# A change to a kernel

A Trainium2 kernel in raw Bass. Each change is traced through the code before it is run; then its result is given, and at the end why.

## The inputs

From the reference program:

~~~python
kernel_name = 'mk_adj_preln_d2_adj_r2_9f16a1'
~~~

The reference program's inputs, by name, type and shape:

~~~text
x: float32 [2048, 512]
adj: float32 [2048, 2048]
L0_gnn_W_seq: float32 [512, 512]
L0_gnn_a1: float32 [32]
L0_gnn_a2: float32 [32]
L0_gnn_W_out: float32 [512, 512]
L0_gnn_b_out: float32 [512]
L1_gnn_W_q: float32 [512, 512]
L1_gnn_b_q: float32 [512]
L1_gnn_W_k: float32 [512, 512]
L1_gnn_b_k: float32 [512]
L1_gnn_W_v: float32 [512, 512]
L1_gnn_b_v: float32 [512]
~~~

## The kernel

This version passes the check below. Parts that the changes do not touch are left out, as marked.

~~~python
from contextlib import ExitStack
import concourse.bass as bass
from concourse import mybir
ALU = mybir.AluOpType
ACT = mybir.ActivationFunctionType
AX_X = mybir.AxisListType.X
F32 = mybir.dt.float32
I32 = mybir.dt.int32
U32 = mybir.dt.uint32
BF16 = mybir.dt.bfloat16
P = 128
N = 2048
D = 512
T = N // P
C = D // P
H = 16
DH = D // H
SX = D + 2 * H
# ... lines 19 to 21 left out
SCALE = float(D) ** -0.5
AR = 4
XR = 6
SG = D + H
TOP = 8
SLOT_TILES = [15, 11, 6, 3, 2, 1, 1, 1]
LONE_RANK = 13 * P + P // 2
FIRST_TILE = 11
ORDER = [(k + FIRST_TILE) % T for k in range(T)]
SLOTS = [sum(n > t for n in SLOT_TILES) for t in ORDER]
FIRST_SLOT = [sum(SLOTS[:k]) for k in range(T + 1)]
# ... lines 33 to 39 stand in the diff
LONE = T - LONE_RANK // P
# ... lines 41 to 56 stand in the diff
SHARED = max(2 * T * 3 * W2 + T * LONE * P + H * LONE * W2, RING * SG + 3 * D)
PAY = TOP + 2 + H
CAPS = [N + 1.0] + [float(P * SLOT_TILES[TOP - 1 - c]) for c in range(1, TOP)]
MASKS = 5 + TOP
FAR = 1e30
LIMIT = 1e4
def build(nc, x, adj, w_seq_d, a1_d, a2_d, w_out_d, b_out_d, wq_d, bq_d, wk_d, bk_d, wv_d, bv_d, out):
    ctx = ExitStack()
    with ctx:
        def sb(name, shape, dt=F32, stack=ctx):
            return stack.enter_context(nc.sbuf_tensor(name, shape, dt))
        def sem(name):
            return ctx.enter_context(nc.semaphore(name))
        psum = ctx.enter_context(nc.psum_tensor("psum", [P, 8, 512], F32))
        bank = [psum[:, i, :] for i in range(8)]
        s2t_dram = nc.dram_tensor("s2t_dram", [H, N], F32, kind="Internal").ap()
        seq_dram = nc.dram_tensor("seq_dram", [N, SG], F32, kind="Internal").ap()
        record_dram = nc.dram_tensor("record_dram", [N, PAY], U32, kind="Internal").ap()
        h1_dram = nc.dram_tensor("h1_dram", [N, D], F32, kind="Internal").ap()
        ident = sb("ident", [P, P])
        ones = sb("ones", [P, 512])
        w_seq = sb("w_seq", [P, C, SX])
        w_out = sb("w_out", [P, C, D])
        w_qk = sb("w_qk", [P, C, DX])
        wv_t = sb("wv_t", [P, C, D])
        bout_bc = sb("bout_bc", [P, D])
        bv_bc = sb("bv_bc", [P, D])
        a_bc = sb("a_bc", [P, 2, DH])
# ... lines 85 to 97 stand in the diff
        neg_s2 = sb("neg_s2", [P, T, H])
        flag = sb("flag", [1, 1], I32)
        slot_no = sb("slot_no", [P, TOP])
        seq_all = sb("seq_all", [P, T, SX])
        stats = sb("stats", [P, XR, 6])
        mv = sb("mv", [P, XR, 2])
        gate = sb("gate", [P, 1])
        power = sb("power", [P, 1])
        veps = sb("veps", [P, XR])
        rstd = sb("rstd", [P, XR])
        nmr = sb("nmr", [P, XR])
        h_t = sb("h_t", [P, 2, D])
        hT = sb("hT", [P, 2, D])
        x_loaded = [sem(f"x_loaded{b}") for b in range(XR)]
        adj_loaded = [sem(f"adj_loaded{b}") for b in range(AR)]
        wseq_loaded, a_loaded, w2_loaded, vec_loaded = (sem(k) for k in "wseq_loaded a_loaded w2_loaded vec_loaded".split())
        id_set, const_ready, masks_ready, before_set = (sem(k) for k in "id_set const_ready masks_ready before_set".split())
        wa_ready, wa_step, u_ready = (sem(k) for k in "wa_ready wa_step u_ready".split())
        var_ready, rstd_ready, ln_ready, h_done, tr_done, hT_done, mm_done, seq_copied = (
            sem(k) for k in "var_ready rstd_ready ln_ready h_done tr_done hT_done mm_done seq_copied".split())
        adj_squared, adj_searched, seq_stored = (sem(k) for k in "adj_squared adj_searched seq_stored".split())
        dve_step, act_step = sem("dve_step"), sem("act_step")
        hot_ready, count_mm, count_ready, place_mm, rank_ready, rec_stored, tab_loaded = (
            sem(k) for k in "hot_ready count_mm count_ready place_mm rank_ready rec_stored tab_loaded".split())
        max_ready, max_tr, diag_ready, max_mm, bad_ready, bad_mm, shift_ready = (
            sem(k) for k in "max_ready max_tr diag_ready max_mm bad_ready bad_mm shift_ready".split())
        exp_done, two_ready, tot_mm, own_ready, tot_bc, head_set, rows_set, ub_ready = (
            sem(k) for k in "exp_done two_ready tot_mm own_ready tot_bc head_set rows_set ub_ready".split())
        rep_ready, setup_mm, setup_copied = (sem(k) for k in "rep_ready setup_mm setup_copied".split())
        first = ctx.enter_context(ExitStack())
        x_ring = sb("x_ring", [P, XR, D], stack=first)
        adj_ring = sb("adj_ring", [P, AR, N], stack=first)
        squares = sb("squares", [P, N], BF16, stack=first)
        w_q = sb("w_q", [P, C, D], stack=first)
        w_k = sb("w_k", [P, C, DX], stack=first)
# ... lines 133 to 138 stand in the diff
        classes = sb("classes", [P, TOP, T], stack=first)
        hot = sb("hot", [P, TOP, T], BF16, stack=first)
        count_b = sb("count_b", [P, 1], BF16, stack=first)
        place = sb("place", [P, TOP, T], stack=first)
        rank_f = sb("rank_f", [P, T], stack=first)
        deg = sb("deg", [P, T], stack=first)
        deg_c = sb("deg_c", [P, T], stack=first)
        bad = sb("bad", [P, 5], stack=first)
        tmp = sb("tmp", [P, T, 2 * H], stack=first)
        caps = sb("caps", [P, TOP], stack=first)
        over = sb("over", [P, TOP], stack=first)
        max_h = sb("max_h", [P, H], stack=first)
        max_t = sb("max_t", [H, 1], stack=first)
        diag = sb("diag", [H, H], stack=first)
        shift = sb("shift", [P, T, H], stack=first)
        d_two = sb("d_two", [P, T - SIGNS, 2, H], stack=first)
# ... lines 155 to 160 left out
        with block:
            @block.sync
            def _(sp):
# ... lines 164 to 192 left out
                sp.dma_start(tab[:, 0:T - FIRST_TILE, :], ranked[:, FIRST_TILE:T, :]).then_inc(tab_loaded, 16)
                sp.dma_start(tab[:, T - FIRST_TILE:T, :], ranked[:, 0:FIRST_TILE, :]).then_inc(tab_loaded, 16)
                sp.wait_ge(tab_loaded, 32)
            @block.gpsimd
            def _(pool):
                pool.memset(ones[:, :], 1.0).then_inc(const_ready, 1)
                pool.memset(ident[:, :], 0.0).then_inc(id_set, 1)
                pool.memset(power[:, :], -0.5).then_inc(id_set, 1)
# ... lines 201 to 207 left out
                def product(k):
                    pool.tensor_tensor(
                        wa_tmp[:, :, :].rearrange("p c (h d) -> p c h d", d=DH),
                        w_seq[:, :, 0:D].rearrange("p c (h d) -> p c h d", d=DH),
                        a_bc[:, k, :].unsqueeze(1).unsqueeze(1).to_broadcast([P, C, H, DH]), ALU.mult).then_inc(wa_step, 1)
                def store(t):
                    pool.wait_ge(seq_copied, t + 1)
                    pool.dma_start(seq_dram[t * P:(t + 1) * P, :], seq_all[:, t, 0:SG]).then_inc(seq_stored, 16)
# ... lines 216 to 233 left out
                pool.iota(record[:, :, TOP], pattern=[[P, T]], base=0, channel_multiplier=1).then_inc(masks_ready, 1)
                pool.memset(bias_rows[:, :, :], 0.0).then_inc(rows_set, 1)
                pool.memset(ones_b[:, :], 1.0).then_inc(rows_set, 1)
# ... lines 237 to 258 left out
                for t in range(T):
                    pool.indirect_dma_start(record_dram[:, :], bass.IndirectOffsetOnAxis(rank[:, t:t + 1], 0),
                                            record[:, t, :], None).then_inc(rec_stored, 16)
                pool.wait_ge(seq_stored, T * 16)
            @block.scalar
            def _(act):
                act.dma_start(w_seq[:, :, 0:D], w_seq_d.rearrange("(c p) n -> p c n", p=P)).then_inc(wseq_loaded, 16)
# ... lines 266 to 271 left out
                def norm(t):
# ... lines 273 to 275 left out
                    act.activation(h_t[:, t % 2, :], x_ring[:, t % XR, :], ACT.Relu, bias=nmr[:, t % XR:t % XR + 1],
                                   scale=rstd[:, t % XR:t % XR + 1]).then_inc(h_done, 1)
# ... lines 278 to 295 left out
                for t in range(T):
# ... lines 297 to 300 left out
                    if t == 4:
                        act.wait_ge(before_set, 2)
                        act.activation(before_b[:, :], before[:, :], ACT.Copy).then_inc(u_ready, 1)
# ... lines 304 to 316 left out
                for m in range(C):
                    act.wait_ge(setup_mm, m + 1)
                    act.activation(w_qk[:, m, 0:HALF], bank[2 * (m % 3)][:, 0:HALF], ACT.Copy)
                    act.activation(w_qk[:, m, HALF:DX], bank[2 * (m % 3) + 1][:, 0:DX - HALF], ACT.Copy).then_inc(setup_copied, 1)
                act.wait_ge(shift_ready, 1)
                act.activation(bd[:, :, 0, :], shift[:, :, :], ACT.Exp)
                act.activation(bd[:, :, 1, :], shift[:, :, :], ACT.Exp, scale=ALPHA).then_inc(exp_done, 1)
                for m in range(C):
                    act.wait_ge(setup_mm, C + m + 1)
                    act.activation(wv_t[:, m, :], bank[2 + m], ACT.Copy).then_inc(setup_copied, 1)
                act.wait_ge(setup_mm, 2 * C + 1)
                act.activation(u_bias_bc[:, 0:HALF], bank[0][:, 0:HALF], ACT.Copy)
                act.activation(u_bias_bc[:, HALF:DX], bank[1][:, 0:DX - HALF], ACT.Copy).then_inc(ub_ready, 1)
# ... lines 330 to 334 left out
            def _(dve):
                n = [0]
                def step(ins):
                    n[0] += 1
                    ins.then_inc(dve_step, 1)
                    dve.wait_ge(dve_step, n[0])
# ... lines 341 to 361 left out
                for t in range(T):
# ... lines 363 to 369 left out
                    dve.max_index(near[:, t, 1, :].bitcast(U32), near[:, t, 0, :], adj_ring[:, b, :]).then_inc(adj_searched, 1)
# ... lines 371 to 389 left out
                dve.tensor_copy(rank[:, :], rank_f[:, :]).then_inc(rank_ready, 1)
                dve.tensor_reduce(max_h[:, :], seq_all[:, :, D:D + H].rearrange("p t h -> p h t"), AX_X, ALU.max).then_inc(max_ready, 1)
# ... lines 392 to 408 left out
                dve.tensor_scalar(diag[:, :], ident[0:H, 0:H], max_t[:, :], None, ALU.mult).then_inc(diag_ready, 1)
# ... lines 410 to 413 left out
                dve.tensor_tensor(shift[:, :, :], seq_all[:, :, D:D + H], s2_max[:, :].unsqueeze(1).to_broadcast([P, T, H]),
                                  ALU.subtract).then_inc(shift_ready, 1)
                dve.tensor_scalar(neg_s2[:, :, :], seq_all[:, :, D:D + H], -1.0, None, ALU.mult)
# ... lines 417 to 420 left out
                step(dve.tensor_reduce(bd_sum[:, 1, :, :], d_two[:, :, :, :].rearrange("p t k h -> p k h t"), AX_X, ALU.add))
                dve.tensor_tensor(bd_sum[:, 2, :, :], bd_sum[:, 0, :, :], bd_sum[:, 1, :, :], ALU.add).then_inc(two_ready, 1)
                def rows_of(i, b, n):
                    high = b.bitcast(BF16).rearrange("p (n two) -> p n two", two=2)[:, :, 1]
                    rest = bias_rest[:, 0:n]
                    rest_high = rest.bitcast(BF16).rearrange("p (n two) -> p n two", two=2)[:, :, 1]
                    step(dve.tensor_tensor(rest, b, high, ALU.subtract))
                    dve.tensor_copy(bias_rows[0:1, i, 0:n], high[0:1, :])
                    dve.tensor_copy(bias_rows[32:33, i, 0:n], rest_high[32:33, :])
                    step(dve.tensor_tensor(bias_rows[64:65, i, 0:n], rest[64:65, :], rest_high[64:65, :], ALU.subtract))
# ... lines 431 to 436 stand in the diff
                dve.wait_ge(head_set, 7)
                dve.tensor_tensor(tot_own[:, :, :], bank[2][0:2 * H, :].rearrange("p (h d) -> p h d", d=DH),
                                  own_head[:, :, :], ALU.mult).then_inc(own_ready, 1)
            @block.tensor
            def _(pe):
                def transposes(t):
                    pe.wait_ge(h_done, t + 1)
                    if t >= 2:
                        pe.wait_ge(hT_done, t - 1)
                    for c in range(C):
                        last = pe.transpose(bank[t % 2][:, c * P:(c + 1) * P], h_t[:, t % 2, c * P:(c + 1) * P], ident[:, :])
                    last.then_inc(tr_done, 1)
                def products(t):
                    pe.wait_ge(hT_done, t + 1)
                    if t >= 2:
                        pe.wait_ge(seq_copied, t - 1)
                    for c in range(C):
                        for i in range(2):
                            last = pe.matmul(bank[2 + 2 * (t % 2) + i][:, 0:SX // 2], hT[:, t % 2, c * P:(c + 1) * P],
                                             w_seq[:, c, i * (SX // 2):(i + 1) * (SX // 2)], start=(c == 0), stop=(c == C - 1))
                    last.then_inc(mm_done, 1)
# ... lines 458 to 473 left out
                pe.matmul(bank[7][:, 0:P], count_b[:, :].to_broadcast([P, P]), before_b[:, :], start=False, stop=True).then_inc(place_mm, 1)
# ... lines 475 to 478 left out
                for m in range(C):
                    if m == 2:
                        pe.wait_ge(max_ready, 1)
                        pe.transpose(bank[6][0:H, P:2 * P], max_h[:, :], ident[:, :]).then_inc(max_tr, 1)
# ... lines 483 to 491 left out
                pe.matmul(bank[7][:, 256:256 + H], ones[0:H, 0:P], diag[:, :]).then_inc(max_mm, 1)
                pe.matmul(bank[6][:, 1:2], ones[:, 0:P], bad[:, 0:1]).then_inc(bad_mm, 1)
# ... lines 494 to 510 left out
                for j in range(SIGNS, T):
                    last = pe.matmul(bank[2][0:2 * H, :], d_two[:, j - SIGNS, :, :].rearrange("p k h -> p (k h)"), seq_all[:, j, 0:D],
# ... lines 513 to 515 left out
                pe.matmul(bank[3][:, 0:2 * H], ones[:, 0:P], bd_sum[:, 2, :, :].rearrange("p k h -> p (k h)")).then_inc(tot_bc, 1)
                pe.wait_ge(own_ready, 1)
                pe.wait_ge(head_set, 7)
                for k in range(2):
                    pe.matmul(bank[4 + k], halves[:, k, :], tot_own[:, :, :].rearrange("p h d -> p (h d)")).then_inc(tot_bc, 1)
        first.close()
        sparse = nc.values_load(flag[0:1, 0:1], min_val=0, max_val=1)
        with nc.If(sparse == 1):
            sparse_layers(nc, dict(locals()))
        with nc.Else():
# ... lines 526 to 534 stand in the diff
            return stack.enter_context(nc.sbuf_tensor("s_" + name, shape, dt))
        def sem(name):
            return ctx.enter_context(nc.semaphore("s_" + name))
        def chain(eng, s):
            n = [0]
            def step(ins):
                n[0] += 1
                ins.then_inc(s, 1)
                eng.wait_ge(s, n[0])
            return step
        own = tab[:, :, TOP:TOP + 1]
        s1_rank = tab[:, :, TOP + 2:].bitcast(F32)
        degree = tab[:, :, TOP + 1].bitcast(F32)
        x1 = sb("x1", [P, T, D])
        lone = sb("lone", [P, LONE, D])
        valid = sb("valid", [P, T, TOP])
        pen = sb("pen", [P, T, TOP])
        has = sb("has", [P, T])
        has_not = sb("has_not", [P, T])
        others = sb("others", [P, T])
        a_fac = sb("a_fac", [P, LONE, H])
        c_fac = sb("c_fac", [P, LONE, H])
        x_got = sem("x_got")
        s1_tr, s1_copied, prep_step, fac_ready, fac_exp = (sem(k) for k in "s1_tr s1_copied prep_step fac_ready fac_exp".split())
        bc_done, sign_done, twos_done, pad_set, r1_done, r2_done, mm_done, evac_done = (
            sem(k) for k in "bc_done sign_done twos_done pad_set r1_done r2_done mm_done evac_done".split())
# ... lines 561 to 587 left out
        u_all = seq_all
# ... lines 589 to 600 left out
        got0 = [sem(f"got0_{t}") for t in range(T)]
        got1 = [sem(f"got1_{t}") for t in range(T)]
        sc_ready, sc_exp, hid_ready, hid_tr, hidT_done, proj_done, elu_exp, x1_ready, var_ready, rstd_ready, ln_ready, h1_done = (
            sem(k) for k in "sc_ready sc_exp hid_ready hid_tr hidT_done proj_done elu_exp x1_ready var_ready rstd_ready ln_ready h1_done".split())
        h1_tr, h1T_done, u_done, u_copied, elu_in, summed, lone_done = (
            sem(k) for k in "h1_tr h1T_done u_done u_copied elu_in summed lone_done".split())
        h1_stored = [sem(f"h1_stored{i}") for i in range(2)]
# ... lines 608 to 612 left out
        with block:
            @block.vector
            def _(dve):
# ... lines 616 to 618 left out
                def split_two(n):
# ... lines 620 to 626 left out
                    dve.tensor_tensor(split[i][:, :, 1, :], split[i][:, :, 0, :], top_half(split[i][:, :, 0, :]),
                                      ALU.subtract).then_inc(r1_done, 1)
# ... lines 629 to 654 left out
                def scores(g):
                    t0, n = GROUPS[g]
                    K, o = SLOTS[t0], FIRST_SLOT[t0]
                    seg = sc[:, o:o + n * K, :].rearrange("p (n k) h -> p n k h", k=K)
                    for t in range(t0, t0 + n):
                        dve.wait_ge(got0[t], 16 * K)
                    lo = G(t0) if n == 1 else (early[:, o:o + n * K, :] if o < EARLY else
                                               late[:, (o - EARLY) % RING:(o - EARLY) % RING + n * K, :])
                    s1 = s1_rank[:, t0:t0 + n, :].unsqueeze(2).to_broadcast([P, n, K, H])
                    step(dve.tensor_tensor(seg, lo[:, :, D:SG].rearrange("p (n k) h -> p n k h", k=K), s1, ALU.add))
                    step(dve.scalar_tensor_tensor(seg, seg, ALPHA, seg, ALU.mult, ALU.max))
                    step(dve.tensor_tensor(seg, seg, pen[:, t0:t0 + n, 0:K].unsqueeze(3).to_broadcast([P, n, K, H]), ALU.add))
                    step(dve.tensor_reduce(top[:, t0:t0 + n, :], seg.rearrange("p n k h -> p n h k"), AX_X, ALU.max))
                    dve.tensor_tensor(seg, seg, top[:, t0:t0 + n, :].unsqueeze(2).to_broadcast([P, n, K, H]),
                                      ALU.subtract).then_inc(sc_ready, 1)
                def normalise(g):
                    t0, n = GROUPS[g]
                    K, o = SLOTS[t0], FIRST_SLOT[t0]
                    seg = sc[:, o:o + n * K, :].rearrange("p (n k) h -> p n k h", k=K)
                    dve.wait_ge(sc_exp, g + 1)
                    step(dve.tensor_reduce(top[:, t0:t0 + n, :], seg.rearrange("p n k h -> p n h k"), AX_X, ALU.add))
                    step(dve.reciprocal(top[:, t0:t0 + n, :], top[:, t0:t0 + n, :]))
                    step(dve.tensor_tensor(seg, seg, top[:, t0:t0 + n, :].unsqueeze(2).to_broadcast([P, n, K, H]), ALU.mult))
                def aggregate(t):
                    hb, K, o = hid[t % 4], SLOTS[t], FIRST_SLOT[t]
                    if t >= 4:
                        dve.wait_ge(hid_tr, t - 3)
                    if not K:
                        dve.tensor_copy(hb, lone[:, t - LONE0, :]).then_inc(hid_ready, 1)
                        return
                    rows = G(t)[:, :, 0:D].rearrange("p k (h d) -> p k h d", h=H)
                    w = sc[:, o:o + K, :].unsqueeze(3).to_broadcast([P, K, H, DH])
                    if K == 1:
                        last = dve.tensor_tensor(hb.rearrange("p (h d) -> p h d", h=H), rows[:, 0, :, :], w[:, 0, :, :], ALU.mult)
                    else:
                        step(dve.tensor_tensor(rows, rows, w, ALU.mult))
                        last = dve.tensor_tensor(hb, G(t)[:, 0, 0:D], G(t)[:, 1, 0:D], ALU.add)
                        for s in range(2, K):
                            step(last)
                            last = dve.tensor_tensor(hb, hb, G(t)[:, s, 0:D], ALU.add)
                    if LONE0 <= t < LONE0 + LONE:
                        step(last)
                        step(dve.tensor_scalar(hb, hb, has[:, t:t + 1], None, ALU.mult))
                        last = dve.scalar_tensor_tensor(hb, lone[:, t - LONE0, :], has_not[:, t:t + 1], hb, ALU.mult, ALU.add)
                    last.then_inc(hid_ready, 1)
# ... lines 700 to 764 left out
            def _(act):
# ... lines 766 to 777 left out
                def exp_scores(g):
                    t0, n = GROUPS[g]
                    o = FIRST_SLOT[t0]
                    seg = sc[:, o:o + n * SLOTS[t0], :]
                    act.wait_ge(sc_ready, g + 1)
                    act.activation(seg, seg, ACT.Exp).then_inc(sc_exp, 1)
                exp_scores(0)
                starts = {t0: g for g, (t0, n) in enumerate(GROUPS)}
                for k in range(T + 3):
# ... lines 787 to 791 left out
                    if k >= 3:
# ... lines 793 to 795 left out
                        act.activation(u_all[:, t, HALF:DX], bank[5 + 2 * (t % 2)][:, 0:DX - HALF], ACT.Copy).then_inc(u_copied, 1)
                    if 2 <= k < T + 2:
# ... lines 798 to 801 left out
                        act.activation(h1T, bank[1], ACT.Copy).then_inc(h1T_done, 1)
                    if 1 <= k < T + 1:
# ... lines 804 to 809 left out
                        act.activation(h_t[:, t % 2, :], x1[:, t, :], ACT.Relu, bias=nm[:, t % 2, :],
                                       scale=rs[:, t % 2, :]).then_inc(h1_done, 1)
                    if k + 4 in starts and k + 4 > 4:
                        exp_scores(starts[k + 4])
                    if k < T:
# ... lines 815 to 819 left out
                        act.activation(e[:, k % 2, :], bank[2 + k % 2], ACT.Relu, scale=-1.0).then_inc(elu_in, 1)
                        act.wait_ge(elu_in, k + 1)
                        act.activation(e[:, k % 2, :], e[:, k % 2, :], ACT.Exp, scale=-1.0).then_inc(elu_exp, 1)
            @block.gpsimd
            def _(pool):
                for n in range(H):
                    i = n % 2
                    pool.wait_ge(r1_done, n + 1)
                    pool.tensor_tensor(split[i][:, :, 2, :], split[i][:, :, 1, :], top_half(split[i][:, :, 1, :]),
                                       ALU.subtract).then_inc(r2_done, 1)
                    pool.indirect_dma_start(x1[:, n, :], None, x[:, :],
                                            bass.IndirectOffsetOnAxis(own[:, n, :], 0)).then_inc(x_got, 16)
                def gather(t):
                    if freed_by(t):
                        pool.wait_ge(hid_ready, freed_by(t))
                    for s in range(SLOTS[t]):
                        pool.indirect_dma_start(G(t)[:, s, :], None, seq_dram[:, :],
                                                bass.IndirectOffsetOnAxis(tab[:, t, s:s + 1], 0)).then_inc(got0[t], 16)
# ... lines 838 to 841 left out
                for t in range(T):
# ... lines 843 to 846 left out
                    pool.tensor_tensor(rs[:, t % 2, :], ve[:, t % 2, :], power[:, :], ALU.pow).then_inc(rstd_ready, 1)
# ... lines 848 to 850 left out
                    pool.indirect_dma_start(h1_dram[:, :], bass.IndirectOffsetOnAxis(own[:, t, :], 0),
                                            h_t[:, t % 2, :], None).then_inc(h1_stored[t % 2], 16)
# ... lines 853 to 855 left out
            def _(pe):
# ... lines 857 to 886 left out
                for k in range(T + 3):
# ... lines 888 to 906 left out
                    if 2 <= k < T + 2:
# ... lines 908 to 911 left out
                        for c in range(C):
                            last = pe.transpose(bank[1][:, c * P:(c + 1) * P], h_t[:, t % 2, c * P:(c + 1) * P], ident[:, :])
                        last.then_inc(h1_tr, 1)
                    if k < T:
                        pe.wait_ge(hidT_done, k + 1)
                        if k >= 2:
                            pe.wait_ge(x1_ready, k - 1)
                        pe.matmul(bank[2 + k % 2], ones_b[:, :], bias_rows[:, 0, 0:D], start=True, stop=False)
                        for c in range(C):
                            last = pe.matmul(bank[2 + k % 2], hidT[:, c * P:(c + 1) * P], w_out[:, c, :],
                                             start=False, stop=(c == C - 1))
                        last.then_inc(proj_done, 1)
                pe.wait_ge(summed, T)
# ... lines 925 to 1099 stand in the diff
     h_t, hT) = (v[k] for k in (
        "x adj out bank ident ones seq_all w_out w_qk wv_t bout_bc bv_bc u_bias_bc s2t_dram h_t hT").split())
    with ctx:
        def sb(name, shape, dt=F32):
            return ctx.enter_context(nc.sbuf_tensor(name, shape, dt))
        def sem(name):
            return ctx.enter_context(nc.semaphore("dense_" + name))
        h1 = sb("d_h1", [P, T, D])
        h1T = sb("d_h1T", [P, C, N])
        adj_t = sb("d_adj", [P, N])
        s2_bc = sb("d_s2", [P, N])
        z = sb("d_z", [P, N])
        s2t = s2_bc
        eT = sb("d_eT", [P, N])
# ... lines 1114 to 1122 left out
        ub_tr = sem("ub_tr")
        s2_tr, s2_copied, s2_stored = sem("s2_tr"), sem("s2_copied"), sem("s2_stored")
        adj_loaded, x_loaded, s2_loaded = sem("adj_loaded"), sem("x_loaded"), sem("s2_loaded")
        pen_ready, score_ready, exp_done, tr_done, eT_done, pv_done, head_done = (
            sem(s) for s in "pen_ready score_ready exp_done tr_done eT_done pv_done head_done".split())
        hidT_tr, hidT_done, proj_done, y_ready, elu_exp, ln_ready, h1_done, h1_tr, h1T_done, x1_stored, x1_ready = (
            sem(s) for s in "hidT_tr hidT_done proj_done y_ready elu_exp ln_ready h1_done h1_tr h1T_done x1_stored x1_ready".split())
        dve_step = sem("dve_step")
        var_ready, rstd_ready = sem("var_ready"), sem("rstd_ready")
        tail_step, l1_step, out_stored = sem("tail_step"), sem("l1_step"), sem("out_stored")
        adj2_loaded, x2_loaded = sem("adj2_loaded"), sem("x2_loaded")
        u_done, u_copied, z_done, z_ready, p_done, p_tr, pT_done, agg_done, agg_ready, aT_tr, aT_done, o_done, o_ready = (
            sem(s) for s in "u_done u_copied z_done z_ready p_done p_tr pT_done agg_done agg_ready aT_tr aT_done o_done o_ready".split())
# ... lines 1136 to 1161 left out
        with block:
            @block.gpsimd
            def _(pool):
                with pool.Fori(0, T) as t:
                    pool.wait_ge(var_ready, t + 1)
                    pool.tensor_tensor(small[:, 3:4], small[:, 5:6], v["power"][:, :], ALU.pow).then_inc(rstd_ready, 1)
            @block.sync
            def _(sp):
                with sp.Fori(0, T) as t:
                    sp.dma_start(adj_t[:, :], adj[bass.ds(t * P, P), :]).then_inc(adj_loaded, 16)
                    sp.dma_start(xt[:, :], x[bass.ds(t * P, P), :]).then_inc(x_loaded, 16)
                    with sp.Fori(0, H) as h:
                        k = t * H + h
                        sp.wait_ge(pv_done, k + 1)
                        sp.dma_start(s2_bc[:, :], s2t_dram[bass.ds(h, 1), :].rearrange("a n -> (a n)").partition_broadcast(P)).then_inc(s2_loaded, 16)
                    sp.wait_ge(h1_done, t + 1)
                    sp.dma_start(x1_dram[bass.ds(t * P, P), :], y[:, :]).then_inc(x1_stored, 16)
                    sp.wait_ge(x1_stored, t * 16 + 16)
                    sp.sem_inc(x1_ready, 1)
                sp.wait_ge(x1_stored, T * 16)
            def dve_tail(dve, t):
# ... lines 1183 to 1202 left out
                dve.tensor_copy(col(h1, t, 0, D), h_t[:, 0, :]).then_inc(tail_step, 1)
                dve.wait_ge(tail_step, at + 6)
            @block.vector
            def _(dve):
                with dve.Fori(0, T) as t:
                    dve.wait_ge(adj_loaded, t * 16 + 16)
                    dve.tensor_scalar(adj_t[:, :], adj_t[:, :], 1.0, MASK, ALU.subtract, ALU.mult).then_inc(pen_ready, 1)
# ... lines 1210 to 1377 left out
def kernel(**inputs):
# ... lines 1379 to 1384 left out
    for name in _INS:
        a = _np.ascontiguousarray(inputs[name])
        arrays[f"in_{name}_dram"] = a
        args.append(nc.dram_tensor(f"in_{name}_dram", a.shape, _mybir.dt.from_np(a.dtype), kind="ExternalInput").ap())
# ... lines 1389 to 1392 left out
~~~

## The check

Each version is built for the chip and then run in the instruction-level simulator with its race detector on. The run must end, and the outputs must be finite and agree with the reference within bounds. A version can fail by a data race, a semaphore race, a deadlock, NaN or inf, wrong values, a read of memory that it has not written, or a refusal by the build. The simulator fills memory that was never written with NaN and refuses most reads of bytes that still belong to an earlier tile. The race detector takes semaphore waits and drains, with what follows from them, as order. Queue order serves between TensorE's matmuls and transposes, except in the row-tile case below; on another engine it does not order a compute instruction's write after an earlier compute instruction's read, whatever the distance. It also counts as data races, when nothing orders them, two engines on one PSUM bank and 32-partition quadrant, reads included; two matmuls from different row tiles of one tiling mode into one bank and quadrant; and two Pool instructions in which different Q7 cores both read or both write the same 16 partitions, the cores being counted from each operand's start partition. A wait on an engine's compute instruction covers its earlier compute instructions. Most reads of SBUF or PSUM bytes last written under another tensor's name are refused, padding included.

## Change 1, to the kernel above

~~~diff
--- before.py
+++ after.py
@@ -33,7 +33,6 @@
 NSLOT = FIRST_SLOT[T]
 EARLY = 4
 RING = 20
-REUSE = 30
 GROUPS = [(0, 4), (5, 1), (6, 1), (7, 1), (8, 1), (9, 2), (11, 3), (14, 2)]
 GATHER = {0: (6,), 1: (7, 8), 3: (9, 10), 4: (11, 12), 5: (13, 14), 6: (15,)}
 LONE0 = ORDER.index(LONE_RANK // P)
@@ -41,16 +40,6 @@
 LN = N - LONE_RANK
 PAD = LONE * P - LN
 SIGNS = 10
-RUNS = []
-for _k in range(T):
-    if RUNS and RUNS[-1][2] == SLOTS[_k]:
-        RUNS[-1][1] += 1
-    else:
-        RUNS.append([_k, 1, SLOTS[_k]])
-RUNS = [r for r in RUNS if r[2]]
-assert all(FIRST_SLOT[r[0]] // REUSE == (FIRST_SLOT[r[0]] + r[1] * r[2] - 1) // REUSE for r in RUNS)
-GATHERED = 6
-AHEAD = 6
 DX = D + 1
 HALF = D // 2 + 1
 W2 = 2 * (DH + 1)
@@ -85,13 +74,9 @@
         bq_col = sb("bq_col", [P, C])
         bk_col = sb("bk_col", [P, C])
         u_bias_bc = sb("u_bias_bc", [P, DX])
-        bias_rows = sb("bias_rows", [P, 2, DX], BF16)
+        bias_rows = sb("bias_rows", [P, 3, DX], BF16)
         ones_b = sb("ones_b", [P, P], BF16)
-        near = sb("near", [P, T, 2, TOP])
-        square = sb("square", [P, T])
-        record = sb("record", [P, T, PAY], U32)
         tab = sb("tab", [P, T, PAY], U32)
-        rank = sb("rank", [P, T], U32)
         s2_max = sb("s2_max", [P, H])
         bd = sb("bd", [P, T, 2, H])
         tot = w_seq[:, :, :].rearrange("p c n -> p (c n)")[:, 0:H * W2].rearrange("p (h k w) -> p h k w", h=H, k=2)
@@ -133,6 +118,10 @@
         w_v = sb("w_v", [P, C, D], stack=first)
         wa_tmp = sb("wa_tmp", [P, C, D], stack=first)
         bq_rep = sb("bq_rep", [P, C, P], stack=first)
+        near = sb("near", [P, T, 2, TOP], stack=first)
+        square = sb("square", [P, T], stack=first)
+        record = sb("record", [P, T, PAY], U32, stack=first)
+        rank = sb("rank", [P, T], U32, stack=first)
         before = sb("before", [P, P], stack=first)
         before_b = sb("before_b", [P, P], BF16, stack=first)
         one_b = sb("one_b", [P, 1], BF16, stack=first)
@@ -431,6 +420,7 @@
                 dve.wait_ge(rows_set, 1)
                 dve.wait_ge(vec_loaded, 4 * 16)
                 rows_of(0, bout_bc[:, :], D)
+                rows_of(2, bv_bc[:, :], D)
                 dve.wait_ge(ub_ready, 1)
                 rows_of(1, u_bias_bc[:, :], DX)
                 dve.wait_ge(tot_mm, 1)
@@ -526,9 +516,9 @@
             dense_layers(nc, dict(locals()))
 def sparse_layers(nc, v):
     ctx = ExitStack()
-    (x, out, psum, bank, ident, ones, seq_all, w_out, w_qk, wv_t, bv_bc, bias_rows, ones_b, h_t, hT, power, w_seq,
+    (x, out, psum, bank, ident, ones, seq_all, w_out, w_qk, wv_t, bias_rows, ones_b, h_t, hT, power, w_seq,
      tab, s2_max, bd, tot, neg_s2, slot_no, seq_dram, h1_dram) = (v[k] for k in (
-         "x out psum bank ident ones seq_all w_out w_qk wv_t bv_bc bias_rows ones_b h_t hT power w_seq "
+         "x out psum bank ident ones seq_all w_out w_qk wv_t bias_rows ones_b h_t hT power w_seq "
          "tab s2_max bd tot neg_s2 slot_no seq_dram h1_dram").split())
     with ctx:
         def sb(name, shape, dt=F32, stack=ctx):
@@ -925,175 +915,201 @@
                 pe.wait_ge(u_copied, T)
                 pe.matmul(bank[7], ones[:, 0:P], h_acc[:, :])
         lone_ctx.close()
-        def run_of(t):
-            for r in RUNS:
-                if r[0] == t:
-                    return r
-            return None
         z_ready, z_exp, agg_ready, a_tr, aT_done, o_done, o_ready, z_step, dot_done, base_ready, sums_ready, weights_ready = (
             sem(k) for k in "z_ready z_exp agg_ready a_tr aT_done o_done o_ready z_step dot_done base_ready sums_ready weights_ready".split())
+        none_set = sem("none_set")
         out_stored = [sem(f"out_stored{i}") for i in range(2)]
         l1 = ctx.enter_context(ExitStack())
-        G1 = sb("G1", [P, REUSE, D], stack=l1)
-        z = sb("z", [P, NSLOT], stack=l1)
-        zq = sb("zq", [P, NSLOT], stack=l1)
-        zc = sb("zc", [P, T], stack=l1)
-        zm, e0, den, z_t = (sb(k, [P, T], stack=l1) for k in ("zm", "e0", "den", "z_t"))
-        h_sum = sb("h_sum", [P, D], stack=l1)
-        junk = sb("junk", [P, 2, D], stack=l1)
-        y1 = sb("y1", [P, 2, D], stack=l1)
-        o_t = sb("o_t", [P, 2, D], stack=l1)
+        G1 = sb("G1", [P, NSLOT - 2 * C, D], stack=l1)
+        z, zq, zp = (sb(k, [P, T, TOP], stack=l1) for k in ("z", "zq", "zp"))
+        zc, zm, e0, den, z_t = (sb(k, [P, T], stack=l1) for k in ("zc", "zm", "e0", "den", "z_t"))
+        none = sb("none", [P, 1], stack=l1)
+        h_sum = w_seq[:, 0, 0:D]
+        junk = w_seq[:, 1:3, 0:D]
+        agg = sb("agg", [P, 2, D], stack=l1)
+        hb = [h_t[:, 0, :], h_t[:, 1, :], agg[:, 0, :], agg[:, 1, :]]
+        o_t = hT[:, :, :]
+        aT = sb("aT", [P, 2, D], stack=l1)
         NONE = -10000.0
+        def row(k):
+            if k < NSLOT - 2 * C:
+                return G1[:, k, :]
+            if k < NSLOT - C:
+                return w_out[:, k - (NSLOT - 2 * C), :]
+            return w_qk[:, k - (NSLOT - C), 0:D]
+        PARTS = [(0, 4), (5, 2), (7, 4), (11, 5)]
+        first_of = {t0: g for g, (t0, n) in enumerate(PARTS)}
         with_slots = [sum(n > 0 for n in SLOTS[:k]) for k in range(T + 1)]
         block = nc.Block()
         with block:
             @block.gpsimd
             def _(pool):
-                def gather(t):
-                    if FIRST_SLOT[t] >= REUSE:
-                        last_slot = FIRST_SLOT[t + 1] - 1 - REUSE
-                        pool.wait_ge(agg_ready, with_slots[sum(f <= last_slot for f in FIRST_SLOT[:T])])
-                    for s in range(SLOTS[t]):
-                        pool.indirect_dma_start(G1[:, (FIRST_SLOT[t] + s) % REUSE, :], None, h1_dram[:, :],
-                                                bass.IndirectOffsetOnAxis(tab[:, t, s:s + 1], 0)).then_inc(got1[t], 16)
-                for t in range(GATHERED):
-                    gather(t)
-                for t in range(T):
+                def put(t):
                     pool.wait_ge(o_ready, t + 1)
                     pool.indirect_dma_start(out[:, :], bass.IndirectOffsetOnAxis(own[:, t, :], 0),
                                             o_t[:, t % 2, :], None).then_inc(out_stored[t % 2], 16)
-                    r = run_of(t + AHEAD)
-                    if r and r[0] >= GATHERED:
-                        for k in range(r[0], r[0] + r[1]):
-                            gather(k)
+                def gather(t):
+                    for s in range(SLOTS[t]):
+                        pool.indirect_dma_start(row(FIRST_SLOT[t] + s), None, h1_dram[:, :],
+                                                bass.IndirectOffsetOnAxis(tab[:, t, s:s + 1], 0)).then_inc(got1[t], 16)
+                for t in range(8):
+                    gather(t)
+                for t in range(T):
+                    put(t)
+                    for k in range(8 + 2 * t, min(10 + 2 * t, T)):
+                        gather(k)
                 for i in range(2):
                     pool.wait_ge(out_stored[i], T // 2 * 16)
             @block.vector
             def _(dve):
                 step = chain(dve, z_step)
-                runs_done, dots = [0], [0]
-                def views(r):
-                    t0, n, K = r
-                    o = FIRST_SLOT[t0]
-                    return t0, n, K, *(a[:, o:o + n * K].rearrange("p (n k) -> p n k", k=K) for a in (z, zq))
-                def bc(a, t0, n, K):
-                    return a[:, t0:t0 + n].unsqueeze(2).to_broadcast([P, n, K])
-                def scores(r):
-                    t0, n, K, zz, qq = views(r)
+                dots = [0]
+                def dot(t):
+                    dve.wait_ge(got1[t], 16 * SLOTS[t])
+                    for s in range(SLOTS[t]):
+                        dots[0] += 1
+                        if dots[0] > 2:
+                            dve.wait_ge(dot_done, dots[0] - 2)
+                        dve.tensor_tensor_reduce(junk[:, dots[0] % 2, :], u_all[:, t, 0:D], row(FIRST_SLOT[t] + s), SCALE, 0.0,
+                                                 ALU.mult, ALU.add, z[:, t, s:s + 1]).then_inc(dot_done, 1)
+                def bc(a, t0, n):
+                    return a[:, t0:t0 + n].unsqueeze(2).to_broadcast([P, n, TOP])
+                def scores(g):
+                    t0, n = PARTS[g]
+                    zz, qq, m = z[:, t0:t0 + n, :], zq[:, t0:t0 + n, :], zm[:, t0:t0 + n]
                     for t in range(t0, t0 + n):
-                        dve.wait_ge(got1[t], 16 * K)
-                        for s in range(K):
-                            k = FIRST_SLOT[t] + s
-                            dots[0] += 1
-                            if dots[0] > 2:
-                                dve.wait_ge(dot_done, dots[0] - 2)
-                            dve.tensor_tensor_reduce(junk[:, k % 2, :], u_all[:, t, 0:D], G1[:, k % REUSE, :], 1.0, 0.0,
-                                                     ALU.mult, ALU.add, z[:, k:k + 1]).then_inc(dot_done, 1)
+                        dot(t)
                     dve.wait_ge(dot_done, dots[0])
-                    step(dve.tensor_tensor(zz, zz, bc(zc, t0, n, K), ALU.add))
-                    step(dve.tensor_scalar(zz, zz, SCALE, None, ALU.mult))
+                    step(dve.tensor_tensor(zz, zz, zp[:, t0:t0 + n, :], ALU.add))
                     step(dve.tensor_scalar(qq, zz, 0.0, NONE, ALU.is_equal, ALU.mult))
                     step(dve.tensor_tensor(zz, zz, qq, ALU.add))
-                    step(dve.tensor_tensor(zz, zz, pen[:, t0:t0 + n, 0:K], ALU.add))
-                    m = zm[:, t0:t0 + n]
                     step(dve.tensor_reduce(m, zz, AX_X, ALU.max))
                     step(dve.tensor_scalar(m, m, NONE, None, ALU.max))
-                    dve.tensor_scalar(e0[:, t0:t0 + n], m, NONE, -1.0, ALU.subtract, ALU.mult)
-                    dve.tensor_tensor(zz, zz, bc(zm, t0, n, K), ALU.subtract).then_inc(z_ready, 1)
-                def normalise(r):
-                    t0, n, K, zz, qq = views(r)
+                    dve.tensor_tensor(zz, zz, bc(zm, t0, n), ALU.subtract).then_inc(z_ready, 1)
+                def normalise(g):
+                    t0, n = PARTS[g]
+                    zz, qq = z[:, t0:t0 + n, :], zq[:, t0:t0 + n, :]
                     d, e_, t_ = (a[:, t0:t0 + n] for a in (den, e0, z_t))
-                    runs_done[0] += 1
-                    dve.wait_ge(z_exp, runs_done[0])
+                    dve.wait_ge(z_exp, g + 1)
+                    dve.tensor_tensor(t_, e_, others[:, t0:t0 + n], ALU.mult)
                     step(dve.tensor_reduce(d, zz, AX_X, ALU.add))
-                    step(dve.tensor_tensor(t_, e_, others[:, t0:t0 + n], ALU.mult))
+                    dve.tensor_tensor(qq, valid[:, t0:t0 + n, :], bc(e0, t0, n), ALU.mult)
                     step(dve.tensor_tensor(d, d, t_, ALU.add))
                     step(dve.reciprocal(d, d))
-                    step(dve.tensor_tensor(qq, valid[:, t0:t0 + n, 0:K], bc(e0, t0, n, K), ALU.mult))
+                    dve.tensor_tensor(e_, e_, d, ALU.mult).then_inc(weights_ready, 1)
                     step(dve.tensor_tensor(zz, zz, qq, ALU.subtract))
-                    dve.tensor_tensor(zz, zz, bc(den, t0, n, K), ALU.mult)
-                    dve.tensor_tensor(e_, e_, d, ALU.mult).then_inc(weights_ready, 1)
-                    dve.wait_ge(weights_ready, runs_done[0])
+                    step(dve.tensor_tensor(zz, zz, bc(den, t0, n), ALU.mult))
                 def aggregate(t):
-                    hb = h_t[:, t % 2, :]
+                    h = hb[t % 4]
                     dve.wait_ge(base_ready, t + 1)
                     for s in range(SLOTS[t]):
-                        k = FIRST_SLOT[t] + s
-                        last = dve.scalar_tensor_tensor(hb, G1[:, k % REUSE, :], z[:, k:k + 1], hb, ALU.mult, ALU.add)
+                        last = dve.scalar_tensor_tensor(h, row(FIRST_SLOT[t] + s), z[:, t, s:s + 1], h, ALU.mult, ALU.add)
                         if s < SLOTS[t] - 1:
                             step(last)
                         else:
                             last.then_inc(agg_ready, 1)
                 def finish(t):
                     dve.wait_ge(o_done, t + 1)
-                    step(dve.tensor_tensor(y1[:, t % 2, :], bank[2 + t % 4], bv_bc[:, :], ALU.add))
                     if t >= 2:
                         dve.wait_ge(out_stored[t % 2], 16 * (t // 2))
-                    dve.scalar_tensor_tensor(o_t[:, t % 2, :], y1[:, t % 2, :], 0.0, x1[:, t, :], ALU.max, ALU.add).then_inc(o_ready, 1)
-                dve.tensor_copy(h_sum[:, :], bank[7]).then_inc(sums_ready, 1)
-                step(dve.tensor_copy(zc[:, :], u_all[:, :, D]))
-                for k in range(T + 2):
-                    r = run_of(k)
-                    if r:
-                        scores(r)
-                        if k >= 2:
-                            finish(k - 2)
-                        normalise(r)
-                    if k < T and SLOTS[k]:
-                        aggregate(k)
-                    if k >= 2 and not r:
-                        finish(k - 2)
+                    dve.scalar_tensor_tensor(o_t[:, t % 2, :], bank[2 + t % 6], 0.0, x1[:, t, :], ALU.max, ALU.add).then_inc(o_ready, 1)
+                step(dve.tensor_copy(h_sum, bank[7]))
+                dve.sem_inc(sums_ready, 1)
+                dve.memset(none[:, :], NONE).then_inc(none_set, 1)
+                step(dve.memset(z[:, :, :], 0.0))
+                step(dve.tensor_scalar(zc[:, :], u_all[:, :, D], SCALE, None, ALU.mult))
+                step(dve.tensor_tensor(zp[:, :, :], pen[:, :, :], zc[:, :].unsqueeze(2).to_broadcast([P, T, TOP]), ALU.add))
+                scores(0)
+                normalise(0)
+                for t in range(4):
+                    aggregate(t)
+                scores(1)
+                finish(0)
+                normalise(1)
+                aggregate(5)
+                finish(1)
+                finish(2)
+                aggregate(6)
+                finish(3)
+                scores(2)
+                finish(4)
+                normalise(2)
+                aggregate(7)
+                finish(5)
+                aggregate(8)
+                finish(6)
+                aggregate(9)
+                finish(7)
+                scores(3)
+                aggregate(10)
+                normalise(3)
+                finish(8)
+                for t in range(11, T):
+                    aggregate(t)
+                    finish(t - 2)
+                finish(T - 2)
+                finish(T - 1)
             @block.scalar
             def _(act):
-                runs = [0]
                 def base_of(t):
-                    if t >= 2:
-                        act.wait_ge(a_tr, t - 1)
-                    if run_of(t):
-                        act.wait_ge(weights_ready, runs[0])
+                    if t >= 4:
+                        act.wait_ge(a_tr, t - 3)
                     if SLOTS[t]:
-                        act.activation(h_t[:, t % 2, :], h_sum[:, :], ACT.Copy, scale=e0[:, t:t + 1]).then_inc(base_ready, 1)
+                        act.activation(hb[t % 4], h_sum, ACT.Copy, scale=e0[:, t:t + 1]).then_inc(base_ready, 1)
                     else:
-                        act.activation(h_t[:, t % 2, :], h_sum[:, :], ACT.Copy, scale=1.0 / N).then_inc(base_ready, 1)
+                        act.activation(hb[t % 4], h_sum, ACT.Copy, scale=1.0 / N).then_inc(base_ready, 1)
+                def exp_scores(g):
+                    t0, n = PARTS[g]
+                    act.wait_ge(z_ready, g + 1)
+                    act.activation(z[:, t0:t0 + n, :], z[:, t0:t0 + n, :], ACT.Exp)
+                    act.activation(e0[:, t0:t0 + n], zm[:, t0:t0 + n], ACT.Exp, bias=none[:, :], scale=-1.0).then_inc(z_exp, 1)
+                    act.wait_ge(weights_ready, g + 1)
                 act.wait_ge(sums_ready, 1)
+                act.wait_ge(none_set, 1)
+                exp_scores(0)
+                base_of(0)
+                base_of(1)
                 for k in range(T):
-                    r = run_of(k)
-                    if r:
-                        t0, n, K = r
-                        o = FIRST_SLOT[t0]
-                        runs[0] += 1
-                        act.wait_ge(z_ready, runs[0])
-                        act.activation(z[:, o:o + n * K], z[:, o:o + n * K], ACT.Exp)
-                        act.activation(e0[:, t0:t0 + n], e0[:, t0:t0 + n], ACT.Exp).then_inc(z_exp, 1)
-                        base_of(k)
-                    if k + 1 < T and not run_of(k + 1):
-                        base_of(k + 1)
                     act.wait_ge(a_tr, k + 1)
                     if k >= 2:
                         act.wait_ge(o_done, k - 1)
-                    act.activation(hT[:, k % 2, :], bank[k % 2], ACT.Copy).then_inc(aT_done, 1)
+                    act.activation(aT[:, k % 2, :], bank[k % 2], ACT.Copy).then_inc(aT_done, 1)
+                    if k + 2 < T:
+                        if k + 2 in first_of:
+                            exp_scores(first_of[k + 2])
+                        base_of(k + 2)
             @block.tensor
             def _(pe):
-                for k in range(T + 1):
-                    if k < T:
-                        if SLOTS[k]:
-                            pe.wait_ge(agg_ready, with_slots[k + 1])
-                        else:
-                            pe.wait_ge(base_ready, k + 1)
-                        if k >= 2:
-                            pe.wait_ge(aT_done, k - 1)
-                        for c in range(C):
-                            last = pe.transpose(bank[k % 2][:, c * P:(c + 1) * P], h_t[:, k % 2, c * P:(c + 1) * P], ident[:, :])
-                        last.then_inc(a_tr, 1)
-                    if k >= 1:
-                        t = k - 1
-                        pe.wait_ge(aT_done, t + 1)
-                        if t >= 4:
-                            pe.wait_ge(o_ready, t - 3)
-                        for c in range(C):
-                            last = pe.matmul(bank[2 + t % 4], hT[:, t % 2, c * P:(c + 1) * P], wv_t[:, c, :],
-                                             start=(c == 0), stop=(c == C - 1))
-                        last.then_inc(o_done, 1)
+                def transposes(k):
+                    if SLOTS[k]:
+                        pe.wait_ge(agg_ready, with_slots[k + 1])
+                    else:
+                        pe.wait_ge(base_ready, k + 1)
+                    if k >= 2:
+                        pe.wait_ge(aT_done, k - 1)
+                    for c in range(C):
+                        last = pe.transpose(bank[k % 2][:, c * P:(c + 1) * P], hb[k % 4][:, c * P:(c + 1) * P], ident[:, :])
+                    last.then_inc(a_tr, 1)
+                def products(t):
+                    pe.wait_ge(aT_done, t + 1)
+                    if t >= 6:
+                        pe.wait_ge(o_ready, t - 5)
+                    if t == 5:
+                        pe.wait_ge(sums_ready, 1)
+                    pe.matmul(bank[2 + t % 6], ones_b[:, :], bias_rows[:, 2, 0:D], start=True, stop=False)
+                    for c in range(C):
+                        last = pe.matmul(bank[2 + t % 6], aT[:, t % 2, c * P:(c + 1) * P], wv_t[:, c, :],
+                                         start=False, stop=(c == C - 1))
+                    last.then_inc(o_done, 1)
+                transposes(0)
+                for k in range(1, T):
+                    if k in first_of:
+                        products(k - 1)
+                        transposes(k)
+                    else:
+                        transposes(k)
+                        products(k - 1)
+                products(T - 1)
 def dense_layers(nc, v):
     ctx = ExitStack()
     (x, adj, out, bank, ident, ones, seq_all, w_out, w_qk, wv_t, bout_bc, bv_bc, u_bias_bc, s2t_dram,
~~~

### Trace

1. Hunks in order.
- Constants: REUSE, RUNS, GATHERED and AHEAD go.
- `bias_rows` grows from 2 to 3 rows of DX bf16.
- near, square, record and rank move to the `first` stack.
- The first block adds `rows_of(2, bv_bc[:, :], D)`.
- sparse_layers drops `bv_bc` from its names.
- The last phase is rewritten: rows in G1, `w_out`, `w_qk`; z as [P,T,TOP] with `zp`; `h_sum` and `junk` in `w_seq`; four `hb` buffers; `o_t` in hT; new aT; banks 2 to 7 for products; a PE bias matmul; new semaphore `none_set`; hand-ordered DVE program.

2. Constants by hand. ORDER is 11..15, 0..10, so SLOTS = 1,1,1,1,0,8,5,4,3,3,3,2,2,2,2,2, and FIRST_SLOT = 0,1,2,3,4,4,12,17,21,24,27,30,32,34,36,38,40. NSLOT is 40 and C is 4, so G1 has 32 rows. `row(k)` gives G1 for t up to 11, w_out 0..3 for t = 12, 13, and w_qk 0..3 for t = 14, 15. PARTS covers 0–3, 5–6, 7–10 and 11–15; only t = 4, with no slots, is outside.

3. Space. After the change the last phase holds 65536 (G1) + 3·512 + 5·64 + 4 + 2·4096 = 75588 bytes per partition. Before it held 61440 + 2·160 + 5·64 + 7·2048 = 76416. The persistent set loses 1024+64+1664+64 = 2816 and gains 1026. This phase and the dense one therefore shrink. The first phase only gains 1026 bytes; its printed tensors come to roughly 195 KB against about 212,800, so the room is ample.

4. Are the moved tensors used after `first.close()`? Neither unpacking tuple names near, square, record or rank. The record DMAs increment rec_stored; the tab loads read record_dram and end with `sp.wait_ge(tab_loaded, 32)`. The wait between those two is in left-out lines, but tab depended on it already. Nothing printed reads the four later.

5. `rows_of(2, bv_bc, D)`: does it reuse `bias_rest` too early? rows_of(0) ends in a step whose wait also covers the two unsynchronised copies before it, so the rewrite of rest is ordered. bv_bc must be among the loads of `vec_loaded, 4 * 16`; the issue lines are left out, while four bias vectors exist (bout, bq, bk, bv). The Pool memset takes `bias_rows[:, :, :]`, row 2 included, with rows_set awaited. The three bf16 parts sit in partitions 0, 32 and 64, and a bf16 ones matmul over 128 partitions sums them: bv to about 24 bits.

6. Accumulation group in `products`: the bias matmul has start=True and four matmuls start=False in the same bank, all of full width. The Trainium skill's PSUM page has the first matmul of a group clear the bits of its bank and the rest accumulate; no other open group shares the bank. For t = 5 the bank is 7, which the DVE reads for h_sum; `if t == 5: pe.wait_ge(sums_ready, 1)` closes that. For t ≥ 6, `o_ready >= t - 5` means finish(t−6) has read the bank: t = 11 needs 6, finishes 0..5, and 5 was bank 7's. Finishes run in ascending order.

7. `step(dve.tensor_copy(h_sum, bank[7]))` and then `dve.sem_inc(sums_ready, 1)`: a sequencer increment does not signal completion by itself, but the step has already waited for the copy. It is ordered.

8. Aliased storage. h_sum is w_seq chunk 0, junk chunks 1 and 2; `tot` in w_seq serves the earlier phase only. Gathers into w_out and w_qk follow the phase whose PE read them: that block is over, and its PE ends with the h_acc matmul after u_copied T. Writing and reading go under each tensor's own name. hT as o_t and h_t as hb[0:2] are written before being read; aT and agg likewise.

9. Score arithmetic. `tensor_tensor_reduce(..., SCALE, 0.0, ...)` gives dot·SCALE, zp = pen + zc·SCALE, so valid entries equal the old (dot+zc)·SCALE, provided pen is 0 there, as the old order implies. For s ≥ SLOTS[t], z is 0 from the memset, plus pen. Those columns of pen are set in left-out lines; the rank order makes those slots invalid, so a pen over the whole tile masks them. `valid` times e0 is then 0 and z becomes 0. e0 is now Exp(−zm + NONE) with bias `none[:, :]`, equal to the old NONE − m; `act.wait_ge(none_set, 1)` precedes it.

10. Orders within scores and normalise. The memset of z is stepped before the first dot. Junk alternates under dot_done ≥ dots−2, and the full dot_done count precedes the add. In normalise, t_ is unsynchronised but the stepped reduce after it covers it; qq reads e0, and the stepped `d + t_` covers it before e_ is overwritten. The write of e_ carries weights_ready, and ACT waits g+1 before base_of. z is stepped before aggregate. exp_scores has two ACT instructions with z_exp on the second, which covers the first.

11. hb reuse. base_of(t) for t ≥ 4 waits a_tr ≥ t−3, the transpose of t−4, which itself followed agg_ready. PE for k = 5 waits with_slots[6] = 5; for k = 4 it takes base_ready ≥ 5. Aggregates go 0–3, 5–15, matching that count. aT slot k%2 is freed by o_done ≥ k−1.

12. Could the hand order deadlock? Start: exp 0, base 0 and 1; aggregates 0 and 1 let transposes 0 and 1 run, ACT then gives bases 2 and 3, and base 4 after transposes(2). At k = 3 ACT waits z_ready 2; DVE gives scores(1) after aggregate(3), needing gathers 5 and 6, issued in Pool's first loop of eight. finish(0) needs o_done 1, already reachable. normalise(1) gets z_exp 2, and base 5 follows.
Then transposes(4) and products(3) need base 5 of base_ready and aT_done 4, both present. finish(4) before normalise(2) needs products(4), which `k in first_of` puts before transposes(5); aT_done 5 comes at ACT k = 4. It closes.

13. Middle: scores(2) needs gathers 8–10, after put(0) and put(1), with finishes 0–3 done. ACT k = 5 needs a_tr 6, from aggregate(5), done. finish(6) needs products(6), ahead of transposes(7). finish(7) needs transposes(8), after aggregate(8). scores(3) needs gathers up to 15 after put(3). normalise(3) needs a_tr 10, transposes(9), agg_ready 9, supplied by aggregate(9). The tail: aggregate(12) needs base 12, hence a_tr 11 from aggregate(10); finish(13) follows aggregate(15); finishes 14 and 15 end. No cycle.

14. DMA counts. got1[t] is awaited only at its full 16·SLOTS[t]. finish(t) waits out_stored[t%2] ≥ 16·(t//2), so one store per semaphore is in flight and o_t is free. The final waits are 8·16 each.

15. Operands: finish has one PSUM input with x1 in SBUF; Pool touches only SBUF and DRAM; banks 0/1 go between PE and ACT under a_tr and aT_done. All legal.

16. Weighing. Nothing printed fails. The riskiest new access is bank 7 under products(5), closed by the sums_ready wait; next, the order of scores and finishes, which steps 12 and 13 carry to the end. Residual doubt lies in unseen pen columns and the bv load. The forecast is a pass.

Verdict before the run: it passes the check (chance of passing: 86 in 100).

### Result

The version passed the check. It also gave the right result on a Trainium2 chip.

## Why change 1 passed

A near version deadlocked:

~~~text
DeadlockException: Deadlock detected!
simulate(): machine quiescent with 7 timeline(s) still parked — deadlock:
  Core 0: DVE waits for PL, PL waits for DVE.
  The program has branches, so an instruction said to be still to come may never run.
  Core 0: DVE is stuck at I-4662 (EventSemaphore, just before kernel.py:971): s_got1_15 (Sem204) is 0 and must be >= 32. PL I-4373 (DMACopy, kernel.py:953) would add 16, but comes 3 instructions after I-4369, where PL is stuck; 1 more instruction would add to it.
[cut]
~~~

From that version to this one:

~~~diff
--- before.py
+++ after.py
@@ -949,12 +949,14 @@
                     pool.indirect_dma_start(out[:, :], bass.IndirectOffsetOnAxis(own[:, t, :], 0),
                                             o_t[:, t % 2, :], None).then_inc(out_stored[t % 2], 16)
-                for t in range(T):
+                def gather(t):
                     for s in range(SLOTS[t]):
                         pool.indirect_dma_start(row(FIRST_SLOT[t] + s), None, h1_dram[:, :],
                                                 bass.IndirectOffsetOnAxis(tab[:, t, s:s + 1], 0)).then_inc(got1[t], 16)
-                    if t >= 6:
-                        put(t - 6)
-                for t in range(T - 6, T):
+                for t in range(8):
+                    gather(t)
+                for t in range(T):
                     put(t)
+                    for k in range(8 + 2 * t, min(10 + 2 * t, T)):
+                        gather(k)
                 for i in range(2):
                     pool.wait_ge(out_stored[i], T // 2 * 16)
~~~

The easiest place to break was Pool's queue, which issues both the gathers and the `out` stores. In order, the DVE runs `finish(7)`, `scores(3)`, `aggregate(10)`, `normalise(3)`, `finish(8)`. `scores(3)` waits on got1[11] to got1[15], and only eight finishes precede it.

Here `for k in range(8 + 2 * t, min(10 + 2 * t, T))` issues gathers 14 and 15 right after `put(3)`, which needs o_ready 4. Finishes 0 to 3 come before even `scores(2)`. That part needs gathers 8 to 10, issued after `put(0)` and `put(1)`.

From t = 6 on, the near version issued the gathers of t and then ran `put(t - 6)`. Gather 15 therefore followed `put(8)`, whose `pool.wait_ge(o_ready, t + 1)` asks for 9, while `finish(8)` lay behind `scores(3)`. The message shows this from the DVE side: s_got1_15 is 0 and must reach 32, which is two gathers of 16, and Pool's increment lies behind the instruction where Pool is stuck. The printed part does not say what that instruction, I-4369, waits for, but the DVE reaches got1[15] only after its wait on got1[14], so gather 14 was issued, and the only wait in Pool's code between gathers 14 and 15 is the one in `put(8)`.

The deciding rule shows in the message: a queue stopped at a wait issues nothing behind it.

The trace in hindsight. The forecast was right. Steps 12 and 13 decided it; step 13's "scores(3) needs gathers up to 15 after put(3)" is the exact closure that the near version lacked, and its counts hold.

Step 3's "roughly 195 KB" is too high for the declarations printed: they add to about 187,000 bytes per partition. Left-out ones such as `bias_rest` cannot be counted; the build's acceptance settles the room. The other totals recount.

Steps 4, 5 and 9 rested on left-out lines: the wait before the `tab` loads, the `bv_bc` load, and the `pen` columns past each tile's slots. The pass and the chip's right result settle these for the inputs used.

To carry over. When one queue issues both input gathers and output stores that wait on results, write out its order against the consumer's hand-written order, and check that every gather a score step waits for precedes any store needing a result that comes after that step.
